# A change to a kernel

A Trainium2 kernel in Tile for eight cores. Each change is traced through the code before it is run; then its result is given, and at the end why.

## The reference

~~~python
import numpy as np
import jax
import jax.numpy as jnp
def _softmax(x, axis=-1):
    return jax.nn.softmax(x, axis=axis)
def _gelu(x):
    return jax.nn.gelu(x, approximate=True)
def _silu(x):
    return jax.nn.silu(x)
def _sigmoid(x):
    return jax.nn.sigmoid(x)
def _layernorm(x, axis=-1, eps=1e-05):
    m = jnp.mean(x, axis=axis, keepdims=True)
    v = jnp.var(x, axis=axis, keepdims=True)
    return (x - m) / jnp.sqrt(v + eps)
def _scatter_add(tgt, idx, src, axis=0):
    return tgt.at[idx].add(src)
def _segment_sum(src, seg, n):
    return jax.ops.segment_sum(src, seg, n)
kernel_name = 'mk_adj_seq_d1_adj_r2_ac45ef'
def setup_float32(seed: int=0):
    np.random.seed(seed)
    _w = jnp.asarray
    def _rec_inputs():
        import jax
        import jax.numpy as jnp
        _gk = jax.random.key(0)
        x = -0.0005207 + 1.001 * jax.random.normal(jax.random.fold_in(_gk, 1), (8, 2048, 128), jnp.float32)
        _w = (1.0 + jnp.arange(2048, dtype=jnp.float32)) ** (-0.5)
        _w = _w / _w.mean()
        _pij = jnp.clip(0.000976562 * _w[:, None] * _w[None, :], 0.0, 1.0)
        _a = jax.random.uniform(jax.random.fold_in(_gk, 2), (8, 2048, 2048)) < _pij
        _a = jnp.logical_or(_a, jnp.eye(2048, dtype=bool))
        _af = _a.astype(jnp.float32)
        _af = _af * jax.random.uniform(jax.random.fold_in(_gk, 3), (8, 2048, 2048), jnp.float32, 0.05, 1)
        adj = _af
        return (x, adj)
    x, adj = _rec_inputs()
    def _L0_gnn_setup():
        import jax, jax.numpy as jnp
        import numpy as np
        ALPHA = 0.2
        key = jax.random.key(0)
        ks = jax.random.split(key, 6)
        B, N, F_IN, F_OUT = (4, 2048, 128, 128)
        return {'input': jax.random.normal(ks[0], (B, N, F_IN), dtype=jnp.float32), 'adj': jax.random.uniform(ks[1], (B, N, N), dtype=jnp.float32), 'W': jax.random.normal(ks[2], (F_IN, F_OUT), dtype=jnp.float32) * (np.sqrt(2.0) / np.sqrt(F_IN)), 'a1': jax.random.normal(ks[3], (F_OUT, 1), dtype=jnp.float32) * 0.1, 'a2': jax.random.normal(ks[4], (F_OUT, 1), dtype=jnp.float32) * 0.1, 'bias': jax.random.normal(ks[5], (N, F_OUT), dtype=jnp.float32) * 0.02}
    _L0_gnn_all = _L0_gnn_setup()
    _L0_gnn_in = {k: v for k, v in _L0_gnn_all.items() if k in ('W', 'a1', 'a2', 'bias')}
    del _L0_gnn_all
    return {'x': x, 'adj': adj, 'L0_gnn_W': _L0_gnn_in['W'], 'L0_gnn_a1': _L0_gnn_in['a1'], 'L0_gnn_a2': _L0_gnn_in['a2'], 'L0_gnn_bias': _L0_gnn_in['bias']}
def reference_float32(x, adj, L0_gnn_W, L0_gnn_a1, L0_gnn_a2, L0_gnn_bias):
    import jax
    import jax.numpy as jnp
    def _L0_gnn_ref(input, adj, W, a1, a2, bias):
        import jax, jax.numpy as jnp
        import numpy as np
        ALPHA = 0.2
        h = jnp.einsum('bnf,fo->bno', input, W)
        f1 = h @ a1
        f2 = h @ a2
        e = f1 + jnp.swapaxes(f2, 1, 2)
        e = jnp.where(e >= 0, e, ALPHA * e)
        attention = jax.nn.softmax(adj * e, axis=1)
        h_prime = jnp.einsum('bij,bjo->bio', attention, h) + bias[None, :, :]
        return h_prime + input
    x = _L0_gnn_ref(x, adj, L0_gnn_W, L0_gnn_a1, L0_gnn_a2, L0_gnn_bias)
    return x
_drawn_inputs = setup_float32
def setup_float32(seed=0):
    import zlib
    import numpy as np
    out = dict(_drawn_inputs(seed))
    spreads = {}
    factors = {'L0_gnn_a1': 3.197, 'L0_gnn_a2': 2.793, 'L0_gnn_bias': 2.837}
    for name, (base, spread) in spreads.items():
        noise = np.random.default_rng([zlib.crc32(name.encode()), seed]).standard_normal(out[name].shape)
        drawn = base * np.exp(spread * noise) if base else spread * noise
        out[name] = jnp.asarray(drawn.astype(out[name].dtype))
    for name, factor in factors.items():
        out[name] = (out[name] * factor).astype(out[name].dtype)
    return out
def setup_inputs():
    return {k: jnp.asarray(v).astype(jnp.bfloat16) for k, v in setup_float32(0).items()}
def reference(**inputs):
    out = reference_float32(**{k: v.astype(jnp.float32) for k, v in inputs.items()})
    return jax.tree.map(lambda v: v.astype(jnp.bfloat16), out)
~~~

## The kernel

This version passes the check below.

~~~python
from contextlib import ExitStack
from concourse import mybir, bass
from concourse.masks import make_identity
from concourse.replica_groups import get_cc_xor_peer_info
B, N, F = 8, 2048, 128
P = 128
NT = N // P
NC, CW = 4, 512
BF = mybir.dt.bfloat16
FH = mybir.dt.float16
F32 = mybir.dt.float32
ACT = mybir.ActivationFunctionType
ALU = mybir.AluOpType
AX = mybir.AxisListType
ET = mybir.EngineType
KIND = "RRTRRTTTTTTTTTTT"
ADD = "BBPBBDPPPMDPPPMP"
XHAT = "ADADAADDADDDDDDD"
ORDER = ("u0 u1 u2 p0 p1 u7 u6 u8 s0 s1 u4 t3 t4 u3 r0 p2 u5 p3 p4 u12 s3 s4 d5 r1 r2 u9 p5 u13 "
         "r3 p6 r4 p7 r5 u14 p8 u11 r6 u10 r7 p9 d10 r8 p10 u15 p11 r9 p12 r10 p13 r11 r12 p14 r13 p15 r14 r15")
POOL = "a2 a2 a6 a6 a7 a8 a8 m9 a7 a12 a13 a11 a11 a12 m14 a13 a15 a15"
GATE = [-1, -1, -1, -1, 0, 3, 3, 5, 5, 6, 6, 6, 8, 11]
BIAS_AFTER, PRE_AFTER = 1, 10
UBUFS = 7
Z_MAX = 1e2
def input_shard_spec():
    return {
        "x": (("core_a", "core_b", "hbm"), None, None),
        "adj": (("core_a", "core_b", "hbm"), None, None),
    }
def safe_y(tc, nc, epool, wpool, spool, adj_v, xT, hj, wsp, f2, ident, wz, y, scratch, base_rows):
    H = N // 2
    f1 = [epool.tile([P, H], F32, name=f"f1f{h}", tag="u") for h in range(2)]
    for c in range(4):
        for h in range(2):
            nc.tensor.matmul(y[c][:], lhsT=wsp[:, 0, h:h + 1].to_broadcast([P, P]), rhs=xT[:, 512 * c:512 * c + 512],
                             start=(h == 0), stop=(h == 1))
        nc.vector.tensor_copy(out=f1[c // 2][:, 512 * (c % 2):512 * (c % 2) + 512], in_=y[c][:])
    for c in range(4):
        base_rows(c, True)
    rows = epool.tile([P, NT, P], BF, name="rows", tag="u")
    e = [epool.tile([P, H], F32, name=f"ef{h}", tag="u") for h in range(2)]
    Pt = wpool.tile([P, N], BF, name="Pf", tag="Pt", bufs=4)
    m = spool.tile([P, 4], F32, name="m")
    z = spool.tile([P, 4], F32, name="zf")
    g = spool.tile([P, 1], F32, name="gf")
    xs = spool.tile([P, F], BF, name="xsf")
    xh = spool.tile([P, F], BF, name="xf", tag="xh")
    with tc.For_i(0, NT, 1) as i:
        nc.scalar.dma_start(out=rows[:], in_=adj_v[:, :, bass.ds(i * P, P)])
        nc.vector.tensor_copy(out=g[:], in_=f2[:, bass.ds(i, 1)])
        nc.vector.tensor_copy(out=xs[:], in_=hj[:, bass.ds(i * F, F)])
        for h in range(2):
            nc.vector.tensor_scalar(out=e[h][:], in0=f1[h][:], scalar1=g[:], scalar2=None, op0=ALU.add)
            nc.vector.scalar_tensor_tensor(out=e[h][:], in0=e[h][:], scalar=0.2, in1=e[h][:], op0=ALU.mult, op1=ALU.max)
            a = scratch[:].bitcast(BF)
            for t in range(8):
                nc.tensor.transpose(a[:, t * P:(t + 1) * P], rows[:, 8 * h + t, :], ident[:])
            nc.vector.tensor_tensor(out=e[h][:], in0=a, in1=e[h][:], op=ALU.mult)
            nc.vector.tensor_reduce(out=m[:, h:h + 1], in_=e[h][:], axis=AX.X, op=ALU.max)
        nc.vector.tensor_tensor(out=m[:, 2:3], in0=m[:, 0:1], in1=m[:, 1:2], op=ALU.max)
        nc.vector.tensor_scalar(out=m[:, 3:4], in0=m[:, 2:3], scalar1=-1.0, scalar2=None, op0=ALU.mult)
        for h in range(2):
            nc.scalar.activation(out=Pt[:, H * h:H * h + H], in_=e[h][:], func=ACT.Exp, bias=m[:, 3:4], accum_out=z[:, h:h + 1])
        nc.vector.tensor_tensor(out=z[:, 2:3], in0=z[:, 0:1], in1=z[:, 1:2], op=ALU.add)
        nc.vector.reciprocal(out=z[:, 3:4], in_=z[:, 2:3])
        nc.vector.tensor_scalar(out=xh[:], in0=xs[:], scalar1=z[:, 3:4], scalar2=None, op0=ALU.mult)
        for c in range(4):
            for k in range(4):
                nc.tensor.matmul(y[c][:, k * P:(k + 1) * P], lhsT=Pt[:, 512 * c + k:512 * c + 512:4], rhs=xh[:],
                                 start=False, stop=False, skip_group_check=True)
    for c in range(4):
        nc.tensor.matmul(y[c][:], lhsT=wz[:, 0:P], rhs=wz[:], start=False, stop=True, skip_group_check=True)
def kernel(tc, ins, outs):
    nc = tc.nc
    x, adj = ins["x"], ins["adj"]
    W, a1, a2, bias = ins["L0_gnn_W"], ins["L0_gnn_a1"], ins["L0_gnn_a2"], ins["L0_gnn_bias"]
    out = outs[0]
    with ExitStack() as stack:
        cpool = stack.enter_context(tc.sbuf_pool(name="const", bufs=1))
        epool = stack.enter_context(tc.sbuf_pool(name="ework", bufs=UBUFS))
        wpool = stack.enter_context(tc.sbuf_pool(name="work", bufs=3))
        spool = stack.enter_context(tc.sbuf_pool(name="small", bufs=4))
        yps = stack.enter_context(tc.psum_pool(name="yps", bufs=1))
        psum = ExitStack()
        aps = psum.enter_context(tc.psum_pool(name="aps", bufs=2))
        xT = cpool.tile([P, N], BF, name="xT")
        hj = cpool.tile([P, NT, F], BF, name="hj")
        Wsb = cpool.tile([P, F], BF, name="Wsb")
        a12 = cpool.tile([P, 2], BF, name="a12")
        bi = cpool.tile([P, NT, F], BF, name="bi")
        adj_v = adj[0].rearrange("(t p) j -> p t j", p=P)
        loads, col = [], {}
        for k in range(NT):
            last = next((l for l in reversed(loads) if l[0] == "R"), None)
            if KIND[k] == "R" and last is not None and len(last[1]) == 1:
                last[1].append(k)
                continue
            loads.append((KIND[k], [k], sum(1 if l[0] == "T" else 2 for l in loads)))
        adj_sb = {}
        for i, (kind, tiles, c0) in enumerate(loads):
            tl = cpool.tile([P, N * len(tiles)], BF, name=f"adj{i}")
            for h, k in enumerate(tiles):
                adj_sb[k], col[k] = tl, c0 + h
        def load(i):
            kind, tiles, c0 = loads[i]
            src = adj[0][:, P * c0:P * (c0 + len(tiles))]
            dst = adj_sb[tiles[0]]
            if kind == "T":
                return nc.sync.dma_start_transpose(out=dst[:], in_=src)
            return nc.sync.dma_start(out=dst[:].rearrange("p (t w) -> p t w", t=NT), in_=src.rearrange("(t p) j -> p t j", p=P))
        nc.sync.dma_start(out=Wsb[:], in_=W[:, :])
        nc.sync.dma_start_transpose(out=xT[:], in_=x[0])
        nc.scalar.dma_start(out=a12[:, 0:1], in_=a1[:, :])
        nc.gpsimd.dma_start(out=a12[:, 1:2], in_=a2[:, :])
        ident = cpool.tile([P, P], BF, name="ident")
        make_identity(nc, ident[:])
        f08 = cpool.tile([P, N], FH, name="f08")
        f02 = cpool.tile([P, N], FH, name="f02")
        f12 = cpool.tile([P, NT, 2], F32, name="f12")
        f2 = f12[:, :, 1]
        f2n = cpool.tile([P, NT], F32, name="f2n")
        wz = cpool.tile([P, 512], BF, name="wz")
        identh = cpool.tile([P, P], FH, name="identh")
        f1s = cpool.tile([P, NT], F32, name="f1s")
        dg = cpool.tile([P, NT, P], BF, name="dg")
        zr = cpool.tile([P, 2 * NT, 2], F32, name="zr")
        zs = cpool.tile([P, 1], F32, name="zs")
        wact = cpool.tile([P, 1], F32, name="wact")
        WT = cpool.tile([P, F], BF, name="WT")
        wsp = cpool.tile([P, 2, 2], BF, name="wsp")
        ones = cpool.tile([P, 1], F32, name="ones")
        flg = cpool.tile([1, 1], mybir.dt.int32, name="flg")
        every = cpool.tile([P, B, NT * F], BF, name="every")
        sync_on = lambda d, m: tc.add_manual_dep(
            d.ins, m.ins.name, mybir.DependencyInfo(mybir.DependencyClass.Sync, mybir.DependencyReason.DATA), reason="pace the loads")
        with tc.manual_schedule(engines={ET.PE, ET.DVE, ET.Activation, ET.Pool, ET.SP}):
            for i in range(len(loads)):
                if GATE[i] < 0:
                    load(i)
            nc.vector.memset(wz[:], 0.0)
            nc.vector.tensor_copy(out=identh[:], in_=ident[:])
            nc.scalar.activation(out=wact[:], in_=wz[:, 0:1], func=ACT.Exp)
            warm = aps.tile([P, 512], F32, name="warm", tag="aT")
            def warm_mm(n, w=512):
                for _ in range(n):
                    nc.tensor.matmul(warm[:, 0:w], lhsT=wz[:, 0:P], rhs=wz[:, 0:w], start=True, stop=True)
            warm_mm(4)
            wt_ps = yps.tile([P, F], BF, name="wt_ps", tag="y0")
            nc.tensor.transpose(wt_ps[:], Wsb[:], ident[:])
            warm_mm(2)
            nc.vector.tensor_copy(out=WT[:], in_=wt_ps[:])
            wa_ps = yps.tile([P, 2], F32, name="wa_ps", tag="y1")
            nc.tensor.matmul(wa_ps[:], lhsT=WT[:], rhs=a12[:], start=True, stop=True)
            warm_mm(3)
            nc.vector.tensor_copy(out=wsp[:, :, 0], in_=wa_ps[:])
            nc.vector.tensor_tensor(out=wsp[:, :, 1], in0=wa_ps[:], in1=wsp[:, :, 0], op=ALU.subtract)
            f2_ps = aps.tile([P, NT, 2, 2], F32, name="f2_ps", tag="aT")
            f1_ps = [yps.tile([P, 512], F32, name=f"f1_{c}", tag=f"y{(c + 2) % 4}") for c in range(4)]
            for c in range(4):
                for h in range(2):
                    nc.tensor.matmul(f1_ps[c][:], lhsT=wsp[:, 0, h:h + 1].to_broadcast([P, P]), rhs=xT[:, 512 * c:512 * c + 512],
                                     start=(h == 0), stop=(h == 1))
                if c == 1:
                    for jt in range(NT):
                        nc.tensor.matmul(f2_ps[:, jt], lhsT=xT[:, P * jt:P * jt + P], rhs=wsp[:], start=True, stop=True)
            def evac(eng, dst, c, scale):
                if eng is nc.vector:
                    eng.tensor_scalar(out=dst[:, 512 * c:512 * c + 512], in0=f1_ps[c][:], scalar1=scale, scalar2=None, op0=ALU.mult)
                else:
                    eng.activation(out=dst[:, 512 * c:512 * c + 512], in_=f1_ps[c][:], func=ACT.Copy, scale=scale)
            evac(nc.vector, f08, 0, 0.8)
            evac(nc.scalar, f08, 1, 0.8)
            nc.vector.tensor_reduce(out=f12[:], in_=f2_ps[:], axis=AX.X, op=ALU.add)
            nc.vector.tensor_scalar(out=f2n[:], in0=f2, scalar1=-0.8, scalar2=None, op0=ALU.mult)
            evac(nc.vector, f08, 2, 0.8)
            evac(nc.scalar, f02, 0, 0.2)
            evac(nc.scalar, f08, 3, 0.8)
            for c in range(1, 4):
                evac(nc.scalar, f02, c, 0.2)
            if "B" in ADD:
                nc.gpsimd.tensor_scalar(out=f1s[:], in0=f12[:, :, 0], scalar1=0.2, scalar2=None, op0=ALU.mult)
                for h in range(2):
                    nc.gpsimd.tensor_tensor(out=dg[:, 8 * h:8 * h + 8, :], in0=ident[:].unsqueeze(1).to_broadcast([P, 8, P]),
                                            in1=f1s[:, 8 * h:8 * h + 8].unsqueeze(2).to_broadcast([P, 8, P]), op=ALU.mult)
            nc.gpsimd.memset(ones[:], 1.0)
            us, ss, aTs, Pts, xhs, halves = {}, {}, {}, {}, {}, {}
            def st_u(jt):
                c = col[jt]
                u = us[jt] = epool.tile([P, N], FH, name="u", tag="u")
                nc.vector.tensor_scalar(out=u[:], in0=f08[:], scalar1=f2n[:, c:c + 1], scalar2=f2[:, c:c + 1],
                                        op0=ALU.max, op1=ALU.add)
            def st_a(jt):
                h = halves[jt] = halves.get(jt, -1) + 1
                sl = slice(1024 * h, 1024 * h + 1024)
                nc.gpsimd.tensor_tensor(out=us[jt][:, sl], in0=us[jt][:, sl], in1=f02[:, sl], op=ALU.add)
            def st_d(jt):
                nc.vector.tensor_tensor(out=us[jt][:], in0=us[jt][:], in1=f02[:], op=ALU.add)
            def st_dma(jt):
                nc.gpsimd.dma_start(out=us[jt][:], in_=f02[:], accum_op=ALU.add)
            def block(jt, t):
                _, tiles, c0 = next(l for l in loads if jt in l[1])
                o = P * (len(tiles) * t + col[jt] - c0)
                return adj_sb[jt][:, o:o + P]
            def st_t(jt):
                if KIND[jt] == "T":
                    aTs[jt] = adj_sb[jt][:]
                elif jt not in aTs:
                    aT = aps.tile([P, N], BF, name="aT", tag="aT")
                    for t in range(NT):
                        nc.tensor.transpose(aT[:, t * P:(t + 1) * P], block(jt, t), ident[:])
                    aTs[jt] = aT[:]
            def st_m(jt):
                s = ss[jt] = wpool.tile([P, N], FH, name="s")
                m = nc.vector.tensor_tensor(out=s[:], in0=aTs[jt], in1=us[jt][:], op=ALU.mult)
                for i, after in enumerate(GATE):
                    if after == jt:
                        sync_on(load(i), m)
                if jt == BIAS_AFTER:
                    d = nc.sync.dma_start(out=bi[:].rearrange("p (c k) f -> p c (k f)", c=4),
                                          in_=bias[:, :].rearrange("(c p k) f -> p c (k f)", c=4, k=4))
                    sync_on(d, m)
            def st_e(jt):
                Pt = Pts[jt] = wpool.tile([P, N], BF, name="Pt", tag="Pt", bufs=4)
                nc.scalar.activation(out=Pt[:], in_=ss[jt][:], func=ACT.Exp, accum_out=zr[:, NT + jt, 0:1])
            zh = cpool.tile([P, NT, 2], F32, name="zh")
            def st_s(jt):
                Pt = Pts[jt] = wpool.tile([P, N], BF, name="Pt", tag="Pt", bufs=4)
                for h in range(2):
                    ps = aps.tile([P, 1024], F32, name="sB", tag="aT")
                    for c in range(2):
                        o = 1024 * h + 512 * c
                        nc.tensor.matmul(ps[:, 512 * c:512 * c + 512], lhsT=identh[:], rhs=ss[jt][:, o:o + 512],
                                         start=True, stop=False, skip_group_check=True)
                        for t in range(4):
                            k = 8 * h + 4 * c + t
                            nc.tensor.matmul(ps[:, 512 * c + P * t:512 * c + P * t + P], lhsT=block(jt, k), rhs=dg[:, k, :],
                                             start=False, stop=(t == 3), skip_group_check=True)
                    nc.scalar.activation(out=Pt[:, 1024 * h:1024 * h + 1024], in_=ps[:], func=ACT.Exp, accum_out=zh[:, jt, h:h + 1])
            def st_r(jt):
                if ADD[jt] == "B":
                    nc.vector.tensor_tensor(out=zr[:, NT + jt, 0:1], in0=zh[:, jt, 0:1], in1=zh[:, jt, 1:2], op=ALU.add)
                rz = zr[:, NT + jt, 1:2]
                nc.vector.reciprocal(out=rz, in_=zr[:, NT + jt, 0:1])
                xh = xhs[jt] = spool.tile([P, F], BF, name="xh", tag="xh")
                if XHAT[jt] == "D":
                    nc.vector.tensor_scalar(out=xh[:], in0=hj[:, col[jt], :], scalar1=rz, scalar2=None, op0=ALU.mult)
                else:
                    nc.scalar.activation(out=xh[:], in_=hj[:, col[jt], :], func=ACT.Copy, scale=rz)
            y = []
            def base_rows(c, start):
                nc.tensor.matmul(y[c][:], lhsT=ident[:], rhs=bi[:, 4 * c:4 * c + 4, :], start=start, stop=False, skip_group_check=True)
                for k in range(4):
                    nc.tensor.matmul(y[c][:, k * P:(k + 1) * P], lhsT=xT[:, 512 * c + k:512 * c + 512:4], rhs=ident[:],
                                     start=False, stop=False, skip_group_check=True)
            def st_y(jt):
                for c in range(4):
                    for k in range(4):
                        nc.tensor.matmul(y[c][:, k * P:(k + 1) * P], lhsT=Pts[jt][:, 512 * c + k:512 * c + 512:4], rhs=xhs[jt][:],
                                         start=(jt == 0), stop=(jt == NT - 1), skip_group_check=True)
            def st_flag():
                for k in range(5):
                    if k == 0:
                        nc.gpsimd.tensor_scalar(out=zr[:, 0:NT, :], in0=f12[:], scalar1=0.205, scalar2=None, op0=ALU.mult)
                    else:
                        nc.gpsimd.tensor_tensor(out=zr[:, 0:NT, :], in0=zr[:, 0:NT, :], in1=zr[:, 0:NT, :], op=ALU.mult)
            if KIND[0] == "R":
                st_t(0)
            for c in range(4):
                h_ps = yps.tile([P, 512], F32, name="h_ps", tag=f"y{(c + 2) % 4}")
                for k in range(4):
                    o = 512 * c + P * k
                    nc.tensor.matmul(h_ps[:, P * k:P * k + P], lhsT=xT[:, o:o + P], rhs=Wsb[:], start=True, stop=True)
                nc.scalar.copy(out=hj[:, 4 * c:4 * c + 4, :], in_=h_ps[:])
            pool_order = POOL.split()
            cc = None
            for tok in ORDER.split():
                op, k = tok[0], int(tok[1:])
                if op == "r" and k == NT - 1:
                    break
                if op == "u":
                    st_u(k)
                elif op == "s":
                    st_s(k)
                elif op == "d":
                    st_d(k)
                elif op == "t":
                    st_t(k)
                elif op == "p":
                    st_t(k)
                    st_m(k)
                    if ADD[k] != "B":
                        st_e(k)
                    if k == 0:
                        y += [yps.tile([P, 512], F32, name=f"y{c}", tag=f"y{c}") for c in range(4)]
                else:
                    st_r(k)
                    st_y(k)
                if tok == f"p{PRE_AFTER}":
                    for c in range(4):
                        base_rows(c, False)
                while pool_order and int(pool_order[0][1:]) in us:
                    pt = pool_order.pop(0)
                    (st_a if pt[0] == "a" else st_dma)(int(pt[1:]))
                if cc is None and not pool_order and tok == "p15":
                    st_flag()
                    cc = stack.enter_context(tc.collective(replica_groups=[list(range(8))], shared_outs=[every[:]], sems=14))
            if True:
                def take_y(c):
                    dst = every[:, 0, 512 * c:512 * c + 512]
                    if c % 2 == 0:
                        nc.scalar.copy(out=dst, in_=y[c][:])
                    else:
                        nc.vector.tensor_copy(out=dst, in_=y[c][:])
                nc.vector.tensor_reduce(out=zs[:], in_=zr[:, 0:2 * NT - 1, :].rearrange("p t a -> p (t a)"), axis=AX.X, op=ALU.add)
                scratch = aps.tile([P, 512], F32, name="scratch", tag="aT")
                fl = scratch[0:1, 0:1]
                nc.tensor.matmul(fl, lhsT=ones[:], rhs=zs[:], start=True, stop=False)
                st_r(NT - 1)
                for h in range(2):
                    nc.tensor.matmul(fl, lhsT=ones[:], rhs=zr[:, 2 * NT - 1, h:h + 1], start=False, stop=(h == 1))
                nc.vector.tensor_scalar(out=flg[:], in0=fl, scalar1=Z_MAX, scalar2=None, op0=ALU.is_le)
                st_y(NT - 1)
                take_y(0)
                take_y(1)
                safe = nc.values_load(flg[0:1, 0:1], engines=[ET.PE, ET.DVE, ET.Activation, ET.SP, ET.Pool], min_val=0, max_val=1)
                with tc.If(safe < 1):
                    safe_y(tc, nc, epool, wpool, spool, adj_v, xT, hj[:].rearrange("p t f -> p (t f)"), wsp, f2, ident, wz, y, scratch,
                           base_rows)
                    take_y(0)
                    take_y(1)
                take_y(2)
                take_y(3)
            psum.close()
        out_v = out.rearrange("b (c p k) f -> p c b (k f)", c=4, k=4)
        pieces = [((1,), 0, 2), ((1,), 2, 4)] + [(w, c, c + 1) for c in range(NC) for w in ((4, 5), (2, 3), (6, 7))]
        for arm in tc.SwitchCoreId([ET.Pool, ET.SP], n=128):
            rank = arm.logical % 8
            info = {r: get_cc_xor_peer_info(arm.logical - rank + r, r) for r in range(1, 8)}
            if rank:
                to = info[rank]
                for c in range(NC):
                    sl = slice(CW * c, CW * c + CW)
                    sem = next(cc.sems[i] for i, (who, lo, hi) in enumerate(pieces) if rank in who and lo <= c < hi)
                    cc.remote_dma(every[:, rank, sl], every[:, 0, sl], remote_sem=sem,
                                  pid=to.peer_pid, routing_id=to.peer_routing_id, dma_engine_mask=to.peer_dma_mask)
            else:
                cc.wait_entry_barrier(synchronizes=[])
                def write(who, lo, hi):
                    if hi - lo == 1:
                        nc.sync.dma_start(out=out_v[:, lo, who[0]:who[-1] + 1, :],
                                          in_=every[:, who[0]:who[-1] + 1, CW * lo:CW * hi])
                    else:
                        nc.sync.dma_start(out=out_v[:, lo:hi, who[0], :],
                                          in_=every[:, who[0], CW * lo:CW * hi].rearrange("p (c w) -> p c w", c=hi - lo))
                write((0,), 0, 1)
                write((0,), 1, 2)
                write((0,), 2, 3)
                for i, (who, lo, hi) in enumerate(pieces):
                    n = (hi - lo) * sum(bin(info[r].peer_dma_mask).count("1") for r in who)
                    cc.wait_inc(cc.sems[i], n, acquire=[every[:, who[0]:who[-1] + 1, CW * lo:CW * hi]])
                    write(who, lo, hi)
                    if i == 0:
                        write((0,), 3, 4)
~~~

## The check

Each version is built for the chip and then run in the instruction-level simulator with its race detector on. The run must end, and the outputs must be finite and agree with the reference within bounds. A version can fail by a data race, a semaphore race, a deadlock, NaN or inf, wrong values, a read of memory that it has not written, or a refusal by the build. The simulator fills memory that was never written with NaN and refuses most reads of bytes that still belong to an earlier tile. Tile gives a tile its slot at its first write; tiles of one tag take their slots in the order in which the code first writes them, while other ready work may be reordered; a deadlock over slots is found when the kernel is built. The race detector takes semaphore waits and drains, with what follows from them, as order. Queue order serves between TensorE's matmuls and transposes, except in the row-tile case below; on another engine it does not order a compute instruction's write after an earlier compute instruction's read, whatever the distance. It also counts as data races, when nothing orders them, two engines on one PSUM bank and 32-partition quadrant, reads included; two matmuls from different row tiles of one tiling mode into one bank and quadrant; and two Pool instructions in which different Q7 cores both read or both write the same 16 partitions, the cores being counted from each operand's start partition. A wait on an engine's compute instruction covers its earlier compute instructions. Most reads of SBUF or PSUM bytes last written under another tensor's name are refused, padding included.

## Change 1, to the kernel above

~~~diff
--- before.py
+++ after.py
@@ -13,16 +13,16 @@
 ALU = mybir.AluOpType
 AX = mybir.AxisListType
 ET = mybir.EngineType
-KIND = "RRTRRTTTTTTTTTTT"
-ADD = "BBPBBDPPPMDPPPMP"
-XHAT = "ADADAADDADDDDDDD"
-ORDER = ("u0 u1 u2 p0 p1 u7 u6 u8 s0 s1 u4 t3 t4 u3 r0 p2 u5 p3 p4 u12 s3 s4 d5 r1 r2 u9 p5 u13 "
-         "r3 p6 r4 p7 r5 u14 p8 u11 r6 u10 r7 p9 d10 r8 p10 u15 p11 r9 p12 r10 p13 r11 r12 p14 r13 p15 r14 r15")
-POOL = "a2 a2 a6 a6 a7 a8 a8 m9 a7 a12 a13 a11 a11 a12 m14 a13 a15 a15"
-GATE = [-1, -1, -1, -1, 0, 3, 3, 5, 5, 6, 6, 6, 8, 11]
+KIND = "RRTTTTTTTTTTTTTT"
+ADD = "DPDMPPDPDPMPMDPP"
+XHAT = "AAAAAADDDAAADDDD"
+ORDER = ("u0 u5 u1 t1 u3 d0 u4 u2 p0 p1 d2 u12 p2 u7 u6 r0 p3 r1 d6 r2 p4 p5 r3 u8 u9 r4 p6 "
+         "u10 r5 p7 d8 u11 p8 r6 p9 u13 p10 r7 u14 r8 r9 p11 u15 r10 p12 d13 r11 p13 r12 p14 r13 p15 r14 r15")
+POOL = "a1 a1 m3 a4 a5 a4 a5 a7 a7 a9 m10 m12 a9 a11 a11 a14 a14 a15 a15"
+GATE = [-1, -1, -1, -1, 0, 2, 2, 2, 4, 4, 7, 7, 9, 11, 11]
 BIAS_AFTER, PRE_AFTER = 1, 10
 UBUFS = 7
-Z_MAX = 1e2
+Z_MAX = 1e25
 def input_shard_spec():
     return {
         "x": (("core_a", "core_b", "hbm"), None, None),
@@ -257,7 +257,7 @@
                 for c in range(4):
                     for k in range(4):
                         nc.tensor.matmul(y[c][:, k * P:(k + 1) * P], lhsT=Pts[jt][:, 512 * c + k:512 * c + 512:4], rhs=xhs[jt][:],
-                                         start=(jt == 0), stop=(jt == NT - 1), skip_group_check=True)
+                                         start=False, stop=(jt == NT - 1), skip_group_check=True)
             def st_flag():
                 for k in range(5):
                     if k == 0:
@@ -293,6 +293,8 @@
                         st_e(k)
                     if k == 0:
                         y += [yps.tile([P, 512], F32, name=f"y{c}", tag=f"y{c}") for c in range(4)]
+                        for c in range(4):
+                            nc.tensor.matmul(y[c][:], lhsT=wz[:, 0:P], rhs=wz[:], start=True, stop=False, skip_group_check=True)
                 else:
                     st_r(k)
                     st_y(k)
~~~

### Trace

1. Hunks in order.
 - `KIND`: one R pair (tiles 0, 1) and fourteen T tiles. This alters the list `loads` and the `adj{i}` tiles.
 - `ADD`, `XHAT`, `ORDER`, `POOL`: no "B", no `s` token, new orders. These touch tags `u`, `s`, `Pt`, `xh`, `aT`.
 - `GATE`: 15 entries.
 - `Z_MAX`: 1e2 becomes 1e25, which bears on `flg` and the `tc.If`.
 - `st_y`: `start=False` throughout, on the four `y` banks.
 - After `p0`: four matmuls of `wz` with `start=True`, one per `y[c]`.

2. Loads. k=0 opens ("R",[0],0) and k=1 joins it. Each later tile k makes ("T",[k],k), so there are 15 loads and `GATE` has 15 entries. `col[k]` equals k. Bytes per partition are 8 KiB + 14 × 4 KiB = 64 KiB; before it was 2 × 8 + 12 × 4 = 64 KiB. Space is unchanged.

3. Is every load issued before its reader? Loads 0–3 (tiles 0–4) are ungated. Load 4 (tile 5) follows m0; loads 5–7 (tiles 6–8) follow m2; loads 8, 9 (tiles 9, 10) m4; loads 10, 11 (tiles 11, 12) m7; load 12 (tile 13) m9; loads 13, 14 (tiles 14, 15) m11. In `ORDER`, p0 precedes p5, p2 precedes p6, p4 precedes p9, p7 precedes p11, p9 precedes p13, p11 precedes p14. Each gate points backwards, so the SP queue cannot form a cycle. The DMA transposes are all issued from SP, one stream, which the Trainium skill's page on DMA treats as free of the two-stream corruption.

4. Are adds complete? `ADD` has D at 0, 2, 6, 8, 13, and `ORDER` has d0, d2, d6, d8, d13, each after its u and before its p. M is 3, 10, 12; P is 1, 4, 5, 7, 9, 11, 14, 15, each twice in `POOL`.
 Running the while loop: u1 frees a1 a1; u3 frees m3; u4 frees a4 a5 a4 a5; u7 frees a7 a7; u9 the first a9; u10 frees m10, m12 and the second a9; u11 a11 a11; u14 a14 a14; u15 a15 a15. p9 comes after u10, p12 after m12, p15 after a15. The list is empty well before `tok == "p15"`, so `st_flag()` and `cc` are made. The count resolves exactly.

5. Tag `u`, seven slots. Could u6 wait for a tile whose multiply comes later on the same engine? Slots come from a free pool. Live tiles: u0 u5 u1 u3 u4 u2 make 6; p0, p1 leave 4; u12 5; p2 4; u7, u6 6; p3–p5 leave 3; u8, u9 5; p6 4; u10 5; afterwards at most 5. Six is the peak, under 7.

6. Tag `Pt`, four slots, held from st_e to st_y. p0 p1 p2 gives 3; r0, p3 gives 3; r1, r2, p4, p5 gives 3; r3, r4, p6 gives 2; r5, p7, p8 gives 3; r6, p9, p10 gives {7,8,9,10} = 4, exactly full; r7 follows before p11. The last trips hold 2. No st_e waits on a later st_y. `xh` is written and consumed inside one r token.

7. Tag `aT`, two slots of 4 KiB: `warm`, `f2_ps`, aT(0) from the early `st_t(0)`, aT(1) from `t1`, then `scratch`. aT(1) waits for the reduce of `f2_ps`, issued earlier. `p0` and `p1` find `jt in aTs` and do not transpose again. `scratch` comes after m0 and m1. PSUM stays at 4 + 4 banks.

8. Buffers that lose their writer: `f1s`, `dg`, `zh`. Their readers are `st_s` and the "B" branch of `st_r`, both unreached now. Column 0 of each z row comes from `accum_out=zr[:, NT + jt, 0:1]` for all 16 tiles, and column 1 from the reciprocal. `zs` reads rows 0–30: rows 0–15 from `st_flag`, the rest through tile 14. All are written first.

9. `Z_MAX`. Each column's z adds exp(0)=1 for most of 2048 rows, so the sum over 2048 columns far exceeds 100. The old limit made `safe` 0 and the branch replaced `y`. With 1e25: f1 has deviation near 5 and f2 near 4.5, so extreme scores lie in the thirties and exp near 1e15; (0.205·18)^16 is about 1e9. The sum is below 1e25, `flg` becomes 1, and the fast result is what leaves the core. It therefore has to be right by itself.

10. Accumulation in `y`. With the old `start=(jt == 0)` on 128-column slices, each k would clear the bits of the whole bank, as the Trainium skill's PSUM page states for `first_mm`, so slices 0–2 would lose tile 0. Now `rhs=wz[:], start=True` covers all 512 columns of each bank once, writing zeros and setting every bit; st_y and `base_rows(c, False)` then add. `wz` is memset beforehand; operands are bf16 SBUF, output one fp32 bank, legal. The first writes of `y0`–`y3` wait for the `h_ps` copies into `hj`, earlier on ACT, so there is no cycle. r0 follows p0, and no later start touches these banks on the fast path. This closes.

11. Values of the fast path. `u` is max(0.8f1, −0.8f2) + f2 + 0.2f1, which equals the leaky sum; `adj` transposed gives [j, i]; z sums over i, matching axis=1. Output row 512c+4p+k agrees among st_y, `base_rows` and `out_v`. Could fp16 hurt? At 16–32 one step is 1/64, so a large term errs by a percent or so, partly cancelled by its own z. exp near 1e15 fits bf16 and fp32, and h/z stays normal. The exact bound is not printed.

12. `base_rows` after p10 needs `bi`, whose load follows m1. `take_y(0)` on ACT and `take_y(1)` on DVE read different banks after the final st_y. The collective part is untouched.

13. Weighing: nothing found fails. The riskiest new access is the 128-column accumulation with `start=False`, now that its result is used; the `wz` matmul with `start=True` over each bank closes it. The residual risk is fp16 accuracy on the newly used path. The forecast is a pass.

Verdict before the run: it passes the check (chance of passing: 88 in 100).

### Result

The version passed the check.

## Why change 1 passed

A near version gave wrong values:

~~~text
AssertionError: relative error 1.031211e-01 > 2e-2
assert 0.10312114753062261 < 0.02
~~~

From that version to this one:

~~~diff
--- before.py
+++ after.py
@@ -258,5 +258,5 @@
                     for k in range(4):
                         nc.tensor.matmul(y[c][:, k * P:(k + 1) * P], lhsT=Pts[jt][:, 512 * c + k:512 * c + 512:4], rhs=xhs[jt][:],
-                                         start=(jt == 0), stop=(jt == NT - 1), skip_group_check=True)
+                                         start=False, stop=(jt == NT - 1), skip_group_check=True)
             def st_flag():
                 for k in range(5):
@@ -294,4 +294,6 @@
                     if k == 0:
                         y += [yps.tile([P, 512], F32, name=f"y{c}", tag=f"y{c}") for c in range(4)]
+                        for c in range(4):
+                            nc.tensor.matmul(y[c][:], lhsT=wz[:, 0:P], rhs=wz[:], start=True, stop=False, skip_group_check=True)
                 else:
                     st_r(k)
~~~

The weakest place is the accumulation in `y[c]`, because `Z_MAX = 1e25` lets the fast result leave the core. `st_y` writes each 2 KiB bank as four 128-column slices. The deciding rule is on the Trainium skill's PSUM page: a `first_mm` matmul clears the written-bits of the whole bank in the quadrants it touches, and a later matmul without it overwrites where the bit is clear.

With `start=(jt == 0)`, the starts of k=1, 2 and 3 clear the bits of the slices before them. After tile 0 only slice 3 keeps its bits, so tile 1 overwrites slices 0 to 2. Twelve of the sixteen slices lose tile 0. That fits the near version's `relative error 1.031211e-01 > 2e-2`: finite and wrong. The message does not name the slices, but the two versions differ only there.

The new matmul with `rhs=wz[:], start=True` covers all 512 columns of each bank once, writes zeros and sets every bit. With `start=False` every tile then adds.

The kernel before the change carried the same faulty start. What protected it, likely, is `Z_MAX = 1e2`: the sum of z exceeds it, so `safe_y` rebuilds the banks, beginning with full-bank starts in `base_rows(c, True)`. In the near version that branch cannot have repaired every core, or the fault would not show.

On a chip. No chip run of this version is shown, and a pass in the simulator leaves that open.

The trace in hindsight. The forecast was right. Step 10 decided it: it gave the bank-wide clear, the loss of tile 0 in slices 0 to 2 and the closing `wz` matmul; the near run's wrong values and the pass with that matmul bear it out. One detail in step 8 is wrong: `f1s` is read neither in `st_s` nor in `st_r` but where `dg` is built, under `if "B" in ADD:`, which is skipped as well, so the step's conclusion stands. The recounts hold: 15 loads and 15 gates, a peak of six `u` tiles, exactly four `Pt` tiles, 64 KiB of adjacency.

Step 9's score and exp magnitudes were estimates, and step 11 left the fp16 error without a bound. The bound is 2e-2 and the pass keeps within it. The near run also supports step 9's claim that the fast result is used, since the branch would have rebuilt `y`.

To carry over. When a change raises the threshold of a fallback so that a fast path's result is finally used, recheck that path's accumulation as if new. Where slices share a PSUM bank, see that no second `start=True` falls in that bank and quadrant after a partial sum has begun.
